# Filler matmuls on the tensor engine ahead of the input transposes of the first attention phase

A Trainium2 kernel in raw Bass, reviewed for correctness before it was run.

## The reference

~~~python
import numpy as np
import jax
import jax.numpy as jnp
def _softmax(x, axis=-1):
    return jax.nn.softmax(x, axis=axis)
def _gelu(x):
    return jax.nn.gelu(x, approximate=True)
def _silu(x):
    return jax.nn.silu(x)
def _sigmoid(x):
    return jax.nn.sigmoid(x)
def _layernorm(x, axis=-1, eps=1e-05):
    m = jnp.mean(x, axis=axis, keepdims=True)
    v = jnp.var(x, axis=axis, keepdims=True)
    return (x - m) / jnp.sqrt(v + eps)
def _scatter_add(tgt, idx, src, axis=0):
    return tgt.at[idx].add(src)
def _segment_sum(src, seg, n):
    return jax.ops.segment_sum(src, seg, n)
kernel_name = 'mk_flamingo_gated_d2_seqx_r8_370c61'
def setup_inputs(seed: int=0):
    np.random.seed(seed)
    _w = jnp.asarray
    def _rec_inputs():
        import jax
        import jax.numpy as jnp
        _rk = jax.random.key(seed)
        x = -0.0002928 + 1 * jax.random.normal(jax.random.fold_in(_rk, 1), (64, 64, 128), jnp.float32)
        _lenS = 64 - jax.random.randint(jax.random.fold_in(_rk, 7), (64,), 0, max(1, 64 // 4) + 1, jnp.int32)
        _lenS2 = 64 - jax.random.randint(jax.random.fold_in(_rk, 8), (64,), 0, max(1, 64 // 4) + 1, jnp.int32)
        _ctx_1024P = jax.random.normal(jax.random.fold_in(_rk, 11), (64, 16, 128), jnp.float32)
        _ctx_1024c = jax.random.dirichlet(jax.random.fold_in(_rk, 511), 0.3 * jnp.ones((16,), jnp.float32), (64, 64))
        _ctx_1024t = jnp.einsum('bsk,bkd->bsd', _ctx_1024c, _ctx_1024P)
        _ctx_1024t = _ctx_1024t * jax.lax.rsqrt(jnp.mean(jnp.square(_ctx_1024t)) + 1e-12) * 0.953939
        ctx_1024 = -1.39393e-06 + 0.999914 * (_ctx_1024t + 0.3 * jax.random.normal(jax.random.fold_in(_rk, 611), (64, 64, 128), jnp.float32))
        _g = jax.random.normal(jax.random.fold_in(_rk, 9001), (2, 2), jnp.float32)
        _g = jnp.sign(_g) * jnp.maximum(jnp.abs(_g), 1.0) + (_g == 0) * 1.0
        g_xattn = _g[0]
        g_ffn = _g[1]
        return (x, ctx_1024, g_xattn, g_ffn)
    x, ctx_1024, g_xattn, g_ffn = _rec_inputs()
    def _L0_xattn_setup():
        import jax, jax.numpy as jnp
        import numpy as np
        B, T, D, H = (2, 256, 128, 16)
        DH = D // H
        key = jax.random.key(seed)
        ks = jax.random.split(key, 11)
        s = 1.0 / np.sqrt(D)
        return {'q': jax.random.normal(ks[0], (B, T, D), jnp.float32), 'k': jax.random.normal(ks[1], (B, T, D), jnp.float32), 'v': jax.random.normal(ks[2], (B, T, D), jnp.float32), 'wq_w': jax.random.normal(ks[3], (D, D), jnp.float32) * s, 'wq_b': jnp.zeros((D,), jnp.float32), 'wk_w': jax.random.normal(ks[4], (D, D), jnp.float32) * s, 'wk_b': jnp.zeros((D,), jnp.float32), 'wv_w': jax.random.normal(ks[5], (D, D), jnp.float32) * s, 'wv_b': jnp.zeros((D,), jnp.float32), 'wo_w': jax.random.normal(ks[6], (D, D), jnp.float32) * s, 'wo_b': jnp.zeros((D,), jnp.float32)}
    _L0_xattn_all = _L0_xattn_setup()
    _L0_xattn_in = {k: v for k, v in _L0_xattn_all.items() if k in ('wq_w', 'wq_b', 'wk_w', 'wk_b', 'wv_w', 'wv_b', 'wo_w', 'wo_b')}
    del _L0_xattn_all
    def _L0_ffn_setup():
        import jax, jax.numpy as jnp
        import numpy as np
        E = 8
        TOP_K = 2
        DIM = 128
        HID = 256
        key = jax.random.key(seed)
        k1, k2, k3, k4, k5 = jax.random.split(key, 5)
        s = 0.02
        x = jax.random.normal(k1, (2, 256, DIM), dtype=jnp.float32)
        Wg = jax.random.normal(k2, (DIM, E), dtype=jnp.float32) * s
        W1 = jax.random.normal(k3, (E, DIM, HID), dtype=jnp.float32) * s
        W2 = jax.random.normal(k4, (E, DIM, HID), dtype=jnp.float32) * s
        W3 = jax.random.normal(k5, (E, HID, DIM), dtype=jnp.float32) * s
        return {'x': x, 'Wg': Wg, 'W1': W1, 'W2': W2, 'W3': W3}
    _L0_ffn_all = _L0_ffn_setup()
    _L0_ffn_in = {k: v for k, v in _L0_ffn_all.items() if k in ('Wg', 'W1', 'W2', 'W3')}
    del _L0_ffn_all
    def _L1_xattn_setup():
        import jax, jax.numpy as jnp
        import numpy as np
        B, L_ENC, L_DEC, D = (16, 64, 128, 128)
        key = jax.random.key(seed)
        k1, k2, k3, k4, k5, k6 = jax.random.split(key, 6)
        encoder_hc = jax.random.normal(k1, (B, L_ENC, D), dtype=jnp.float32)
        decoder_hq = jax.random.normal(k2, (B, L_DEC, D), dtype=jnp.float32)
        w_sim = jax.random.normal(k3, (3 * D,), dtype=jnp.float32) * 0.02
        b_sim = jax.random.normal(k4, (1,), dtype=jnp.float32) * 0.02
        W_qv = jax.random.normal(k5, (4 * D, D), dtype=jnp.float32) * 0.02
        b_qv = jax.random.normal(k6, (D,), dtype=jnp.float32) * 0.02
        return {'encoder_hc': encoder_hc, 'decoder_hq': decoder_hq, 'w_sim': w_sim, 'b_sim': b_sim, 'W_qv': W_qv, 'b_qv': b_qv}
    _L1_xattn_all = _L1_xattn_setup()
    _L1_xattn_in = {k: v for k, v in _L1_xattn_all.items() if k in ('w_sim', 'b_sim', 'W_qv', 'b_qv')}
    del _L1_xattn_all
    def _L1_ffn_setup():
        import jax, jax.numpy as jnp
        import numpy as np
        E = 8
        K = 2
        R = 64
        ALPHA = 128.0
        SCALING = ALPHA / R
        key = jax.random.key(seed)
        k0, k1, k2, k3 = jax.random.split(key, 4)
        B, S, D = (4, 512, 128)
        x = jax.random.normal(k0, (B, S, D), jnp.float32)
        Wg = jax.random.normal(k1, (E, D), jnp.float32) * 0.02
        bg = jnp.zeros((E,), jnp.float32)
        W1 = jax.random.normal(k2, (E, R, D), jnp.float32) * (1.0 / np.sqrt(D))
        W2 = jax.random.normal(k3, (E, D, R), jnp.float32) * 0.02
        return {'x': x, 'Wg': Wg, 'bg': bg, 'W1': W1, 'W2': W2}
    _L1_ffn_all = _L1_ffn_setup()
    _L1_ffn_in = {k: v for k, v in _L1_ffn_all.items() if k in ('Wg', 'bg', 'W1', 'W2')}
    del _L1_ffn_all
    return {'x': x, 'ctx_1024': ctx_1024, 'g_xattn': g_xattn, 'g_ffn': g_ffn, 'L0_xattn_wq_w': _L0_xattn_in['wq_w'], 'L0_xattn_wq_b': _L0_xattn_in['wq_b'], 'L0_xattn_wk_w': _L0_xattn_in['wk_w'], 'L0_xattn_wk_b': _L0_xattn_in['wk_b'], 'L0_xattn_wv_w': _L0_xattn_in['wv_w'], 'L0_xattn_wv_b': _L0_xattn_in['wv_b'], 'L0_xattn_wo_w': _L0_xattn_in['wo_w'], 'L0_xattn_wo_b': _L0_xattn_in['wo_b'], 'L0_ffn_Wg': _L0_ffn_in['Wg'], 'L0_ffn_W1': _L0_ffn_in['W1'], 'L0_ffn_W2': _L0_ffn_in['W2'], 'L0_ffn_W3': _L0_ffn_in['W3'], 'L1_xattn_w_sim': _L1_xattn_in['w_sim'], 'L1_xattn_b_sim': _L1_xattn_in['b_sim'], 'L1_xattn_W_qv': _L1_xattn_in['W_qv'], 'L1_xattn_b_qv': _L1_xattn_in['b_qv'], 'L1_ffn_Wg': _L1_ffn_in['Wg'], 'L1_ffn_bg': _L1_ffn_in['bg'], 'L1_ffn_W1': _L1_ffn_in['W1'], 'L1_ffn_W2': _L1_ffn_in['W2']}
def reference(x, ctx_1024, g_xattn, g_ffn, L0_xattn_wq_w, L0_xattn_wq_b, L0_xattn_wk_w, L0_xattn_wk_b, L0_xattn_wv_w, L0_xattn_wv_b, L0_xattn_wo_w, L0_xattn_wo_b, L0_ffn_Wg, L0_ffn_W1, L0_ffn_W2, L0_ffn_W3, L1_xattn_w_sim, L1_xattn_b_sim, L1_xattn_W_qv, L1_xattn_b_qv, L1_ffn_Wg, L1_ffn_bg, L1_ffn_W1, L1_ffn_W2):
    import jax
    import jax.numpy as jnp
    def _L0_xattn_ref(q, k, v, wq_w, wq_b, wk_w, wk_b, wv_w, wv_b, wo_w, wo_b):
        import jax, jax.numpy as jnp
        import numpy as np
        B, T, D, H = (2, 256, 128, 16)
        DH = D // H
        b, t, d = q.shape
        wq = (q @ wq_w.T + wq_b).reshape(b, t, H, DH)
        wk = (k @ wk_w.T + wk_b).reshape(b, t, H, DH)
        wv = (v @ wv_w.T + wv_b).reshape(b, t, H, DH)
        scores = jnp.einsum('bthd,bshd->bhts', wq, wk) / jnp.sqrt(jnp.float32(DH))
        probs = jax.nn.softmax(scores, axis=-1)
        attn = jnp.einsum('bhts,bshd->bthd', probs, wv)
        attn = attn.reshape(b, t, d)
        return attn @ wo_w.T + wo_b
    def _L0_ffn_ref(x, Wg, W1, W2, W3):
        import jax, jax.numpy as jnp
        import numpy as np
        E = 8
        TOP_K = 2
        DIM = 128
        HID = 256
        B, T, C = x.shape
        xf = x.reshape(-1, C)
        logits = xf @ Wg
        top_w, top_i = jax.lax.top_k(logits, TOP_K)
        top_w = jax.nn.softmax(top_w, axis=-1)
        one_hot = jax.nn.one_hot(top_i, E, dtype=xf.dtype)
        combine = jnp.einsum('nk,nke->ne', top_w, one_hot)
        h = jnp.einsum('nc,ech->enh', xf, W1)
        g = jnp.einsum('nc,ech->enh', xf, W2)
        y = jnp.einsum('enh,ehc->enc', jax.nn.silu(h) * g, W3)
        out = jnp.einsum('enc,ne->nc', y, combine)
        return out.reshape(B, T, C)
    def _L1_xattn_ref(encoder_hc, decoder_hq, w_sim, b_sim, W_qv, b_qv):
        import jax, jax.numpy as jnp
        import numpy as np
        B, L_ENC, L_DEC, D = (16, 64, 128, 128)
        d = encoder_hc.shape[-1]
        w1, w2, w3 = (w_sim[:d], w_sim[d:2 * d], w_sim[2 * d:])
        Sim = (encoder_hc @ w1)[:, :, None] + (decoder_hq @ w2)[:, None, :] + jnp.einsum('bid,bjd->bij', encoder_hc * w3, decoder_hq) + b_sim[0]
        A = jax.nn.softmax(Sim, axis=2)
        hq_hat = jnp.einsum('bij,bjd->bid', A, decoder_hq)
        Batt = jax.nn.softmax(jnp.max(Sim, axis=2), axis=1)
        hc_bar = jnp.einsum('bi,bid->bd', Batt, encoder_hc)[:, None, :]
        hc_hat = jnp.broadcast_to(hc_bar, encoder_hc.shape)
        feats = jnp.concatenate([encoder_hc, hq_hat, encoder_hc * hq_hat, encoder_hc * hc_hat], axis=-1)
        hcq = feats @ W_qv + b_qv
        return hcq
    def _L1_ffn_ref(x, Wg, bg, W1, W2):
        import jax, jax.numpy as jnp
        import numpy as np
        E = 8
        K = 2
        R = 64
        ALPHA = 128.0
        SCALING = ALPHA / R
        orig_shape = x.shape
        D = orig_shape[-1]
        xf = x.reshape(-1, D)
        logits = xf @ Wg.T + bg
        top_gates, top_idx = jax.lax.top_k(logits, K)
        top_gates = jax.nn.softmax(top_gates, axis=-1)
        h = jax.nn.gelu(jnp.einsum('nd,erd->enr', xf, W1), approximate=False)
        eout = SCALING * jnp.einsum('enr,edr->ned', h, W2)
        sel = jnp.take_along_axis(eout, top_idx[:, :, None], axis=1)
        out = jnp.sum(top_gates[:, :, None] * sel, axis=1)
        return out.reshape(orig_shape)
    x = x + jnp.tanh(g_xattn[0]) * _L0_xattn_ref(_layernorm(x, axis=-1), ctx_1024, ctx_1024, L0_xattn_wq_w, L0_xattn_wq_b, L0_xattn_wk_w, L0_xattn_wk_b, L0_xattn_wv_w, L0_xattn_wv_b, L0_xattn_wo_w, L0_xattn_wo_b)
    x = x + jnp.tanh(g_ffn[0]) * _L0_ffn_ref(_layernorm(x, axis=-1), L0_ffn_Wg, L0_ffn_W1, L0_ffn_W2, L0_ffn_W3)
    x = x + jnp.tanh(g_xattn[1]) * _L1_xattn_ref(_layernorm(x, axis=-1), ctx_1024, L1_xattn_w_sim, L1_xattn_b_sim, L1_xattn_W_qv, L1_xattn_b_qv)
    x = x + jnp.tanh(g_ffn[1]) * _L1_ffn_ref(_layernorm(x, axis=-1), L1_ffn_Wg, L1_ffn_bg, L1_ffn_W1, L1_ffn_W2)
    return x
_drawn_inputs = setup_inputs
def setup_inputs(seed=0):
    import zlib
    import numpy as np
    out = dict(_drawn_inputs(seed))
    spreads = {'g_ffn': (-1.0, 0.6),
     'L0_xattn_wq_b': (0.0, 0.36),
     'L0_xattn_wk_b': (0.0, 2.0),
     'L0_xattn_wv_b': (0.0, 0.1),
     'L0_xattn_wo_b': (0.0, 0.1),
     'L1_ffn_bg': (0.0, 0.302)}
    factors = {'L0_ffn_Wg': 8.0,
     'L0_ffn_W1': 8.0,
     'L0_ffn_W2': 7.874,
     'L0_ffn_W3': 7.968,
     'L1_xattn_w_sim': 7.428,
     'L1_xattn_b_qv': 7.847}
    for name, (base, spread) in spreads.items():
        noise = np.random.default_rng([zlib.crc32(name.encode()), seed]).standard_normal(out[name].shape)
        drawn = base * np.exp(spread * noise) if base else spread * noise
        out[name] = jnp.asarray(drawn.astype(out[name].dtype))
    for name, factor in factors.items():
        out[name] = (out[name] * factor).astype(out[name].dtype)
    return out
~~~

## The kernel before

This version passed the check below.

Parts that the change does not touch are left out, as marked.

~~~python
from contextlib import ExitStack
import numpy as np
import concourse.bass as bass
from concourse import mybir
F32 = mybir.dt.float32
BF16 = mybir.dt.bfloat16
F32R = mybir.dt.float32r
U32 = mybir.dt.uint32
ACT = mybir.ActivationFunctionType
ALU = mybir.AluOpType
AX = mybir.AxisListType.X
P = 128
D = 128
L = 64
NH = 16
DH = D // NH
NG = 4
HG = NH // NG
E = 8
HID = 256
R = 64
SCALING = 2.0
TOKENS = 64 * L
EPS = 1e-5
HALVES = 2
REGION = TOKENS + P
ROWS = E * REGION + E * P
TURN = 8
PACK = 10
RK = 2 * P + 2 * E
TB = RK + 4 * E
PAIRS = 2 * TOKENS // P
NB = PAIRS + E - 1
NBF = PAIRS // HALVES - (E - 1)
NBH = PAIRS // HALVES + E
NW = NBF - PACK + 1
NS = 3 * E
WRITTEN = {1: "a_x", 2: "c_sum", 3: "c_x"}
WRITES = {1: 1, 2: 2, 3: 1}
FAR = -1e30
CH = TOKENS // P
UA = CH // 2
UH = UA // HALVES
UT = UH + 3
U4 = CH // 4
UG = U4 // HALVES
S_BANK, OWN_BANK = (7, 3), (3, 7)
LG_FIRST = 2
X_FIRST = (0, 4, 12, 20, CH)
stats_units = {0: 0, 1: U4, 2: U4 + UA, 3: 0}
gated = {1: 0, 3: UA}
TAIL = 16
CTX = 22
COMB = 53
KEPT = UA // 4
BQ, BK, BV, W1S, W2S, W3S = range(6)
C_ID, C_KM, C_VM, C_IO, C_BI, C_UP, C_RG, C_RC, C_TR, C_P, C_RW, C_RE, C_ST, C_BD = (
    0, 128, 132, 134, 142, 144, 272, 280, 288, 352, 353, 354, 356, 380)
C_N = C_BD + 2 * NB
R_BO, R_BQV, R_BG = 0, 128, 256
R_N = 264
# ... lines 62 to 89 left out
def flamingo(nc, x, ctx_tok, ctx_t, wq, wk, wv, wo, cols, rows, gates, consts, far,
             f0_wg, f0_w12, f0_w3, wqv, f1_wg, f1_w1, f1_w2, out):
    with ExitStack() as stack:
        def sb(name, shape, dt=F32):
            return stack.enter_context(nc.sbuf_tensor(name, shape, dt))
        def sem(name):
            return stack.enter_context(nc.semaphore(name))
# ... lines 97 to 120 left out
        QK = sb("QK", [P, U4, 4 * P])
        QT = QK[:, 0, :].rearrange("p (s t) -> p s t", s=2)
# ... lines 123 to 126 left out
        PT = sb("PT", [P, NG, 512])
# ... lines 128 to 237 left out
        bank = [stack.enter_context(nc.psum_tensor(f"bank{i}", [P, 512], F32)) for i in range(8)]
        sent = nc.dram_tensor("sent", (ROWS, D), F32, kind="Internal").ap()
        done = nc.dram_tensor("done", (NB * P, D), F32, kind="Internal").ap()
# ... lines 241 to 257 left out
        START_AT_ONE = {
# ... lines 259 to 1251 left out
                        moments(2, u, 4)
                if t == COMB + 7:
                    norm(0, 4, xn[:, 0], "c_ln", 2)
                if t == NB - 4:
                    c_bm(0)
                    c_bsub(0)
                if t == NB - 3:
                    norm(1, 4, xn[:, 1], "c_ln", 2)
            moments(2, 2, 4)
            c_rsm(0, 0)
            c_bs(0)
            c_br(0)
            c_wrow(0)
            c_wbd(0)
            c_rmx(1)
            c_nmx(1)
            c_ehq(0)
            c_hcs(0)
            c_ehc(0, 0)
            both(3, 0)
            def d_gate(u, s, k):
                v.wait_ge(S("d_gelu"), 1 + u * 4 + (k + 1))
                if k == 0:
                    v.wait_ge(S("cmb"), u + 1)
                wait(v, S("d_ht"), u * 4 + k)
                nc.vector.tensor_tensor(hgg[:, k % 2, :].rearrange("p (e r) -> p e r", r=R),
                                        hg[:, k % 2, :].rearrange("p (e r) -> p e r", r=R),
                                        cmb[:, s, k, :].unsqueeze(2).to_broadcast([P, E, R]), ALU.mult).then_inc(S("d_hgg"), 1)
            def d_acc(u, k):
                v.wait_ge(S("d_y"), 1 + u * 4 + (k + 1))
                xk = xs[:, u * 4 + k, :]
                nc.vector.tensor_tensor(xk, bank[(6, 0)[k % 2]][:, 0:D], xk, ALU.add).then_inc(S("d_x"), 1)
            def d_share(u):
                v.wait_ge(S("oh"), UA + u * 2 + 2)
                v.wait_ge(S("w"), u * 2 + 2)
                for h, w in enumerate((w1g, w2g)):
                    nc.vector.tensor_tensor(oh[:, h], oh[:, h], w[:].unsqueeze(2).to_broadcast([P, 4, E]), ALU.mult).then_inc(S("ohw"), 1)
            def d_cmb(u, s):
                v.wait_ge(S("ohw"), u * 2 + 2)
                nc.vector.tensor_tensor(cmb[:, s], oh[:, 0], oh[:, 1], ALU.add).then_inc(S("cmb"), 1)
            def weigh(u):
                as_float(u)
                one_hot(u)
                denominator(u)
                inverse(u)
                first_weight(u)
                second_weight(u)
                d_share(u)
                d_cmb(u, u % 2)
            def choose(u):
                b = bank[OWN_BANK[u // UG] if u % UG else LG_FIRST]
                logits(3, u, 4, b[:, 0:4 * E].rearrange("p (c e) -> p c e", e=E))
                largest(3, u, 4)
                experts(3, u, 4)
            back_in = {0: 3, UG - 2: 4, UG: 7}
            def it_c(u, end):
                s, was, first = u % 2, u > end - UG, end - UG
                if u + 1 == end:
                    choose(first)
                if was:
                    c_x(u - 1, 1 - s)
                if u + 1 < end:
                    c_rsm(u + 1, 1 - s)
                    c_bm(u + 1)
                    c_bsub(u + 1)
                if u + 2 < end:
                    v.wait_ge(S("c_hc"), u + 1)
                    norm(u + 2, 4, xn[:, s], "c_ln", 2)
                if u + 2 == end:
                    v.wait_ge(S("c_hc"), u + 1)
                    norm(first, 4, xn[:, 0], "d_ln", 3)
                if u + 1 < end:
                    c_bs(u + 1)
                    c_br(u + 1)
                    c_wrow(u + 1)
                if u in back_in and u != 0:
                    both(back_in[u], 0)
                if was:
                    sums(3, u - 1, 4)
                if u == 0:
                    both(3, 1)
                if u + 1 < end:
                    c_wbd(u + 1)
                if was:
                    moments(3, u - 1, 4)
                if u == 0:
                    sums(2, 3, 4)
                if u in back_in and u != 0:
                    both(back_in[u], 1)
                if u + 1 < end:
                    c_ehq(u + 1)
                if u + 2 < end:
                    c_rmx(u + 2)
                    c_nmx(u + 2)
                if u + 1 < end:
                    c_hcs(u + 1)
                    c_ehc(u + 1, 1 - s)
                if u == 0:
                    moments(2, 3, 4)
                if u == UG:
                    sums(2, 7, 4)
                    moments(2, 7, 4)
            def it_d(u, end):
                s, nxt, into_c = u % 2, u + 1 < end, u + 1 == end < U4
                d_gate(u, s, 1)
                if u + 2 < end:
                    v.wait_ge(S("d_xt"), u + 1)
                    norm(u + 2, 4, xn[:, s], "d_ln", 3)
                elif end < U4:
                    v.wait_ge(S("d_xt"), u + 1)
                    norm(u + 2, 4, xn[:, s], "c_ln", 2)
                if u > end - UG:
                    d_acc(u - 1, 3)
                if u == UG - 2:
                    comb(5, 1, 0)
                d_gate(u, s, 2)
                if nxt:
                    choose(u + 1)
                if u == UG - 2:
                    comb(5, 1, 1)
                    sums(2, 5, 4)
                    moments(2, 5, 4)
                if into_c:
                    c_rmx(end)
                    c_nmx(end)
                d_gate(u, s, 3)
                if nxt:
                    as_float(u + 1)
                d_acc(u, 0)
                if into_c:
                    c_rsm(end, 0)
                    comb(6, 0, 0)
                    comb(6, 0, 1)
                if nxt:
                    one_hot(u + 1)
                    denominator(u + 1)
                    inverse(u + 1)
                    first_weight(u + 1)
                d_acc(u, 1)
                if nxt:
                    second_weight(u + 1)
                    d_share(u + 1)
                    d_cmb(u + 1, 1 - s)
                    d_gate(u + 1, 1 - s, 0)
                if u == UG - 3:
                    comb(5, 0, 0)
                    comb(5, 0, 1)
                if into_c:
                    c_bm(end)
                    c_bsub(end)
                d_acc(u, 2)
                if into_c:
                    d_acc(u, 3)
                    c_bs(end)
                    c_br(end)
                    c_wrow(end)
                    c_wbd(end)
                    c_rmx(end + 1)
                    c_nmx(end + 1)
                    comb(6, 1, 0)
                    comb(6, 1, 1)
                    c_ehq(end)
                    c_hcs(end)
                    c_ehc(end, 0)
                    sums(2, 6, 4)
                    moments(2, 6, 4)
                elif not nxt:
                    d_acc(u, 3)
            for end in (UG, U4):
                first = end - UG
                for u in range(first, end):
                    it_c(u, end)
                v.wait_ge(S("c_hc"), end)
                norm(first + 1, 4, xn[:, 1], "d_ln", 3)
                weigh(first)
                c_x(end - 1, 1)
                d_gate(first, 0, 0)
                sums(3, end - 1, 4)
                moments(3, end - 1, 4)
                if first == 0:
                    sums(2, UG, 4)
                    moments(2, UG, 4)
                for u in range(first, end):
                    it_d(u, end)
        @block.tensor
        def _(pe):
            start_at_one(pe, "tensor")
            mm = nc.tensor.matmul
            pe.wait_ge(prep, 7)
            mm(bank[7][:, 0:D], bvb[:], wo_s[:], start=True, stop=True).then_inc(prep_pe, 1)
            def transposes(done, dst, src, n):
                for c in range(n):
                    last = nc.tensor.transpose(dst[:, P * c:P * (c + 1)], src(c), ident)
                last.then_inc(S(done), 1)
            def unread(b, n):
                for _ in range(n):
                    mm(bank[b][:], onb[:], rbias[:, 1:2, :].to_broadcast([P, 4, D]), start=True, stop=True)
            def a_xt(u, s):
                pe.wait_ge(S("a_ln"), u + 1)
                wait(pe, S("a_qks"), u)
                transposes("a_xt", bank[4], lambda c: xn[:, s, c, :], 2)
            def a_v(u, s):
                pe.wait_ge(S("a_nrm"), 1 + u)
                for b in range(4):
                    for e in range(2):
                        last = mm(bank[5][L * e:L * (e + 1), L * b:L * (b + 1)], cT[:, s, L * b:L * (b + 1)],
                                  wv_eo[:, e, :], start=True, stop=True)
                last.then_inc(S("a_v"), 1)
            def a_qk(u, s):
                pe.wait_ge(S("a_xts"), u + 1)
                pe.wait_ge(ld_cT[s], (u - s) * 8 + 16)
                mm(bank[4][:, 0:2 * P], wq_s[:], xT[:, 0, 0:2 * P], start=True, stop=True)
                mm(bank[4][:, 2 * P:4 * P], wk_s[:], cT[:, s, 0:2 * P], start=True, stop=True).then_inc(S("a_qk"), 1)
            def a_s(u, s, first):
                if first == 0:
                    pe.wait_ge(S("a_qks"), u + 1)
                wait(pe, S("a_sub"), u * 4 + first)
                for p in range(2):
                    for g in range(2):
                        rows_g = slice(32 * (first + g), 32 * (first + g + 1))
                        for b in range(2):
                            t = P * p + L * b
                            last = mm(bank[g][L * b:L * (b + 1), 256 * p:256 * (p + 1)], QT[rows_g, s, t:t + L],
                                      Kb[rows_g, s, :, t:t + L], start=True, stop=True)
                        if p == 1:
                            last.then_inc(S("a_s"), 1)
            def a_pt(u, s, g):
                pe.wait_ge(S("a_exp"), u * 4 + (g + 1))
                wait(pe, S("a_pts"), u * 4 + g)
                transposes("a_pt", bank[6 + g % 2], lambda c: Pr[:, s, g, P * c:P * (c + 1)], 4)
            def a_pv(u, s, g):
                pe.wait_ge(S("a_pts"), 1 + u * 4 + (g + 1))
                if g == 0:
                    pe.wait_ge(S("a_vs"), u + 1)
                for p in range(2):
                    for h in range(2):
                        for b in range(2):
                            m = (p * 8 + 2 * g + h) * 18
                            c = P * (2 * p + h) + L * b
                            last = mm(bank[5][L * b:L * (b + 1), m:m + 18], PT[:, g, c:c + L],
                                      Vb[:, s, 2 * p + b, 2 * g + h, :], start=True, stop=True)
                if g == NG - 1:
                    last.then_inc(S("a_pv"), 1)
            def a_at(u):
                pe.wait_ge(S("a_nrm"), 1 + u + 1)
                pe.wait_ge(S("a_x"), 1 + u)
                transposes("a_at", bank[2], lambda c: att[:, D * c:D * (c + 1)], 2)
            def a_y(u):
                if isinstance(u, int) and u == 0:
                    pe.wait_ge(S("rbias"), 1)
                pe.wait_ge(S("a_ats"), u + 1)
                mm(bank[2][:, 2 * P:4 * P], onb[:], rbias[:, 0:1, :].to_broadcast([P, 2, D]), start=True, stop=False, skip_group_check=True)
                for c in range(2):
                    last = mm(bank[2][:, P * (2 + c):P * (3 + c)], attT[:, P * c:P * (c + 1)], wo_s[:],
                              start=False, stop=True, skip_group_check=True)
                last.then_inc(S("a_y"), 1)
            def r_x(w, s):
                pe.wait_ge(S("r_ln"), w + 1)
                pe.wait_ge(S("r_run"), w + 1)
                rows = xr_end if isinstance(w, int) and w == UA - 1 else xr[:, s]
                transposes("r_xt", bank[3], lambda c: rows[:, c, :], 2)
            def r_lg(w):
                pe.wait_ge(S("r_xts"), w + 1)
                for c in range(2):
                    last = mm(bank[3][:, 2 * P + E * c:2 * P + E * (c + 1)], xT[:, 1, P * c:P * (c + 1)], f0g_s[:], start=True, stop=True)
                last.then_inc(S("lgp"), 1)
            def r_rank(w):
                pe.wait_ge(S("r_m"), w + 1)
                of = [bank[3][:, RK + E * c:RK + E * (c + 1)] for c in range(3)]
                mm(of[0], upb[:], chosen[:, 0, :], start=True, stop=True)
                mm(of[1], onb[:], chosen[:, 0, :], start=True, stop=False)
                mm(of[1], upb[:], chosen[:, 1, :], start=False, stop=True)
                mm(of[2], onb[:], chosen[:, 0, :], start=True, stop=False)
                mm(of[2], onb[:], chosen[:, 1, :], start=False, stop=True).then_inc(S("r_rank"), 1)
            def t_row(h):
                n, blocks = NW if h == 0 else NB - NW, ((0, NBF), (NBF, NB))[h]
                m = blocks[1] - blocks[0]
                pe.wait_ge(S("t_col"), h + 1)
                mm(bank[3][0:1, TB:TB + m], first_row[:, h:h + 1], cst[:, C_ID + blocks[0]:C_ID + blocks[1]], start=True, stop=True)
                for k in range(2):
                    w = C_BD + k * NB + h * NW
                    last = mm(bank[3][0:1, TB + m + n * k:TB + m + n * (k + 1)], en[:, h:h + 1], cst[:, w:w + n], start=True, stop=True)
                last.then_inc(S("t_row"), 1)
            pe.wait_ge(S("r_prep"), 1)
            pe.wait_ge(ld_f0g, 16)
            def it_a(u, s):
                if has(u):
                    a_pt(u, s, 0)
                    a_pt(u, s, 1)
                if isinstance(u, int) and u == UT + 1:
                    pe.wait_ge(S("table"), 1)
                if has(u - 3):
                    r_rank(u - 3)
                if has(u + 2):
                    a_xt(u + 2, s)
                if has(u - 1):
                    a_at(u - 1)
                if has(u):
                    a_v(u, s)
                if has(u + 1):
                    a_s(u + 1, 1 - s, 0)
                if has(u - 2):
                    r_x(u - 2, s)
                if has(u):
                    a_pt(u, s, 2)
                    a_pt(u, s, 3)
                if has(u - 1):
                    a_y(u - 1)
                if has(u + 2):
                    a_qk(u + 2, s)
                if has(u - 2):
                    r_lg(u - 2)
                if has(u + 1):
                    a_s(u + 1, 1 - s, 2)
                if has(u):
                    a_pv(u, s, 0)
                    a_pv(u, s, 1)
                    a_pv(u, s, 2)
                    a_pv(u, s, 3)
                if isinstance(u, int) and u == UT:
                    pe.wait_ge(S("lgs"), u - 1)
                    t_row(0)
            pipelined(pe, it_a, -3, 3, UT, UA)
            pe.wait_ge(S("table"), 1)
            pe.wait_ge(ld_f0, 32)
            pe.wait_ge(S("w12_l"), E)
            words = {}
            def block_of(turn):
                return max(TURN * turn - 3, 0)
            def load_word(turn):
                if block_of(turn) >= NW:
                    pe.wait_ge(S("table"), 2)
                t = block_of(turn)
                words[turn] = pe.value_load(table[0:1, 0, t:t + 1], min_val=0, max_val=E ** PACK - 1)
            def expert(t, behind):
                turn = t // TURN
                return (words[turn] >> (3 * (t - behind - block_of(turn)))) & (E - 1)
            def b_step(t):
                q, first, last = t % TURN, min(t, TURN), NB - 1 - t
                k = q % 2
                if last >= 0:
                    pe.wait_ge(ld_b[q % 4], (t - q % 4) * 4 + 16)
                    if first >= 1:
                        pe.wait_ge(S("b_xls"), t)
                    transposes("b_xt", bank[4], lambda c: xb[:, q % 4, :], 1)
                if first >= 1 and last >= -1:
                    e = expert(t, 1)
                    pe.wait_ge(S("b_xls"), t)
                    high, low = (w[:, bass.ds(e, 1), :].rearrange("p e n -> p (e n)") for w in (f0w12_h, f0w12_l))
                    mm(bank[1 - k][:], xbh[:, 1 - k, :], high, start=True, stop=False)
                    mm(bank[1 - k][:], xbh[:, 1 - k, :], low, start=False, stop=False)
                    mm(bank[1 - k][:], xbl[:, 1 - k, :], high, start=False, stop=True).then_inc(S("b_hg"), 1)
                if q == TURN // 2 and t + TURN // 2 <= NB + 2:
                    load_word(t // TURN + 1)
                if first >= 2 and last >= -2:
                    pe.wait_ge(S("b_act"), t - 1)
                    if first >= 3:
                        pe.wait_ge(S("b_ats"), t - 2)
                    transposes("b_at", bank[6], lambda c: act[:, k, P * c:P * (c + 1)], 2)
                if first >= 3:
                    e = expert(t, 3)
                    pe.wait_ge(S("b_ats"), t - 2)
                    if first >= 4:
                        pe.wait_ge(S("b_ys"), t - 3)
                    else:
                        pe.wait_ge(S("a_x"), 1 + UA)
                    for j in range(2):
                        last_mm = mm(bank[2][:, 0:D], aT[:, 1 - k, j, :],
                                     f0w3_s[:, bass.ds(e, 1), j, :].rearrange("p e n -> p (e n)"), start=j == 0, stop=j == 1)
                    last_mm.then_inc(S("b_y"), 1)
            load_word(0)
            for t in range(4 * TURN):
                b_step(t)
                if t == 0:
                    r_rank(UA - 3)
                    a_at(UA - 1)
                if t == 1:
                    r_x(UA - 2, (UA - 2) % 2)
                    a_y(UA - 1)
                if t == 2:
                    r_lg(UA - 2)
                if t == 4:
                    r_rank(UA - 2)
                if t == 5:
                    r_x(UA - 1, (UA - 1) % 2)
                if t == 6:
                    r_lg(UA - 1)
                if t == 9:
                    r_rank(UA - 1)
                if t == 17:
                    t_row(1)
            pe.wait_ge(prep, 10)
            def c_xt(u, s):
                pe.wait_ge(S("c_ln"), u + 1)
                transposes("c_xt", bank[5], lambda c: xn[:, s, c, :], 4)
            def c_s(u, s):
                pe.wait_ge(ld_cC, 32 * U4)
                pe.wait_ge(S("c_e3"), u + 1)
                wait(pe, S("c_exp"), u)
                b = bank[S_BANK[u // UG]]
                mm(b[:], farb[:, 0:P], farb[:, P:5 * P], start=True, stop=False, skip_group_check=True)
# ... lines 1653 to 1722 left out
            for t in range(4 * TURN, NB + 3):
# ... lines 1724 to 1731 left out
                if t == NB - 2:
                    c_xt(1, 1)
            unread(6, 6)
            c_s(1, 1)
            c_pt(0, 0)
# ... lines 1737 to 1769 left out
            def it_d(u, end):
# ... lines 1771 to 1797 left out
                if into_c:
# ... lines 1799 to 1803 left out
                    c_hc(end, 0)
                    unread(2, 4)
                    pe.wait_ge(S("d_x"), 1 + 4 * end)
            pe.wait_ge(ld_f1, 48)
            for end in (UG, U4):
                for u in range(end - UG, end):
                    it_c(u, end)
                unread(4, 4)
                pe.wait_ge(S("c_x"), 1 + end)
                for u in range(end - UG, end):
                    it_d(u, end)
def kernel(**inputs):
# ... lines 1816 to 1843 left out
    args = {n: nc.dram_tensor(n + "_dram", v.shape, mybir.dt.from_np(v.dtype), kind="ExternalInput").ap()
            for n, v in arrays.items()}
    args["out"] = nc.dram_tensor("out_dram", (TOKENS, D), F32, kind="ExternalOutput").ap()
# ... lines 1847 to 1850 left out
~~~

## The change

The change keeps the tensor engine's array busy in the first attention phase, so that its clock is less likely to fall back to half rate while it waits on other engines. Two full-bank matmuls whose results nobody reads are issued by the existing helper `unread` into bank 4, just before `a_xt` transposes the normalised tokens into that bank. They come after the waits that free the bank, and the transposes and `a_qk` then overwrite what they leave.

~~~diff
--- before.py
+++ after.py
@@ -1448,8 +1448,9 @@
                     mm(bank[b][:], onb[:], rbias[:, 1:2, :].to_broadcast([P, 4, D]), start=True, stop=True)
             def a_xt(u, s):
                 pe.wait_ge(S("a_ln"), u + 1)
                 wait(pe, S("a_qks"), u)
+                unread(4, 2)
                 transposes("a_xt", bank[4], lambda c: xn[:, s, c, :], 2)
             def a_v(u, s):
                 pe.wait_ge(S("a_nrm"), 1 + u)
                 for b in range(4):
~~~

## The check

The check is the build for the chip, then a run in the instruction-level simulator with its race detector on. The run must end, and the outputs must be finite and agree with the reference within bounds. The ways it can end:

A. it passes
B. a data race: two accesses to the same memory (SBUF, PSUM or DRAM) that nothing orders, a PSUM bank conflict among them
C. a semaphore race: a wait that different increments can meet, or an increment or clear that is not ordered with a wait and can change what the wait sees
D. deadlock or hang: instructions wait on each other for ever, whether the build finds the cycle, the simulator stops, or the run times out
E. NaN or inf turns up in an output or on the way
F. wrong values: finite, but they differ from the reference by more than the check allows
G. a read of memory that was never written or still holds another tile's data, or an access out of bounds
H. the build refuses the kernel: no space, an operand or instruction that the hardware rules do not allow, or a check of the builder such as low-precision accumulation
I. the chip stops the program with an error

## The review, before the run

The only new instructions are two matmuls per call of `a_xt`. Each writes all 512 columns of bank 4 and reads `onb[:]` and `rbias[:, 1:2, :]`. No semaphore is incremented or waited on by them.

**Bank 4 as destination: safe.** The old transposes wrote columns 0 to 255; the fillers also cover 256 to 511, where `a_qk` leaves K. The call sits behind `wait(pe, S("a_qks"), u)`. In `a_s` the tensor engine uses both `QT` and `Kb` after one wait, `pe.wait_ge(S("a_qks"), u + 1)`. So that semaphore must already stand for both evacuations. The old transposes also shared the bank with any late reader of K, so a missing order there would already have been a bank conflict.

**Order inside the bank: safe.** Fillers, transposes and `a_qk` are all on the tensor engine. `a_qk` waits for `a_xts` before overwriting. Later users such as `b_xt` and `unread(4, 4)` come after the phase.

**Accumulation bits: safe.** The fillers carry `start=True, stop=True`. The transposes overwrite, and both `a_qk` matmuls carry `start=True`. No accumulation group is open in bank 4.

**Counts and deadlock: safe.** No increment moves. The body also works in the rolled part of `pipelined(pe, it_a, -3, 3, UT, UA)`, since the filler operands do not depend on `u`.

**Shapes and build rules: safe.** The same matmul form is already used by `unread(6, 6)` and `unread(4, 4)`.

**Operands: the doubtful place.** Elsewhere `unread` runs only after `pe.wait_ge(prep, 10)`, long after the first attention phase. Here the first call is `a_xt(0, s)` in `it_a(-2)`. By then the tensor engine has waited for:
- `prep` at 7
- `r_prep` at 1
- `ld_f0g` at 16
- `a_ln` at 1

The wait that names `rbias` is in `a_y`: `if isinstance(u, int) and u == 0: pe.wait_ge(S("rbias"), 1)`. `a_y(0)` is issued in `it_a(1)`. Before it come `a_xt(0)`, `a_xt(1)`, `a_xt(2)` and `a_xt(3)`, since `a_xt(u + 2)` precedes `a_y(u - 1)` in the same trip. So eight fillers read `rbias` before the wait that guards it.

`rbias` very likely depends on this engine's own preparation. `mm(bank[7][:, 0:D], bvb[:], wo_s[:], ...)` increments `prep_pe`, and another engine then folds the product into the output bias. That happens after `prep` reached 7, so the 7 cannot cover it.

For `a_xt(0)`, `a_ln` would help only if the engine that signals it finished `rbias` before the first norm. An explicit `rbias` wait three trips later suggests that it did not.

Row 1 holds the second block's bias and may be written separately. If that is one of the first seven `prep` steps, the read is ordered. If it is among steps 8 to 10 or under `rbias`, it may not be. The hidden preparation code decides this. `onb` has the same question in milder form: its first old use is also `a_y(0)`, although `prep` or `r_prep` may cover it.

That the result is discarded does not help, because an unordered read still counts as a race. If the read comes before the write, it picks up what the memory held before. The transposes and `a_qk` would overwrite what the fillers make of it, so wrong output values are unlikely.

**Numerics:** unchanged if the reads are legal.

Least trust: the read of `rbias[:, 1:2, :]` by the fillers of `a_xt(0)` to `a_xt(3)`, ahead of `S("rbias")`. The repair would be to move that wait, and any `prep` count needed, ahead of `pipelined`, or to use operands already covered by `prep` at 7.

Chances: A 25%, B 53%, C 1%, D 2%, E 9%, F 1%, G 7%, H 1%, I 1%.

Forecast: B

## The result

The version failed with a data race.

~~~text
RaceCondition: Single-core race (core 0)
WRITE(rbias) without proper synchronization with prior op READ(rbias) which is PE instruction #3, but this WRITE is only synchronized with PE instructions through #1.
Prior Instruction I-6595 :  PE Matmult out=[dt.float32@bank4_set:[[512, 128], [1, 512]]] in=[dt.bfloat16@rbias_set+128:[[256, 128], [0, 4], [1, 128]], dt.bfloat16@onb_set:[[128, 128], [1, 128]]] start_tensor_calc=True stop_tensor_calc=True tile_size=(128, 128) tile_position=(0, 0) 
Current Instruction I-3637 : DVE TensorCopy wait:S[rpart]>=5 out=[dt.bfloat16@rbias_set:[[256, 1], [1, 256]]] in=[dt.bfloat16@rpart_set:[[768, 1], [1, 256]]] 
~~~

## The repair

A later version passed the same check. Against the failing version:

~~~diff
--- before.py
+++ after.py
@@ -1443,19 +1443,20 @@
                 for c in range(n):
                     last = nc.tensor.transpose(dst[:, P * c:P * (c + 1)], src(c), ident)
                 last.then_inc(S(done), 1)
             def unread(b, n):
                 for _ in range(n):
                     mm(bank[b][:], onb[:], rbias[:, 1:2, :].to_broadcast([P, 4, D]), start=True, stop=True)
             def a_xt(u, s):
                 pe.wait_ge(S("a_ln"), u + 1)
                 wait(pe, S("a_qks"), u)
-                unread(4, 2)
+                if not isinstance(u, int) or u >= 2:
+                    unread(4, 2)
                 transposes("a_xt", bank[4], lambda c: xn[:, s, c, :], 2)
             def a_v(u, s):
                 pe.wait_ge(S("a_nrm"), 1 + u)
                 for b in range(4):
                     for e in range(2):
                         last = mm(bank[5][L * e:L * (e + 1), L * b:L * (b + 1)], cT[:, s, L * b:L * (b + 1)],
                                   wv_eo[:, e, :], start=True, stop=True)
                 last.then_inc(S("a_v"), 1)
             def a_qk(u, s):
~~~

## Why

The fault is the added line `unread(4, 2)` in `a_xt`. The helper it calls reads `onb[:]` and `rbias[:, 1:2, :]` on the tensor engine. For at least one of the early calls nothing orders that read against the vector engine's write of `rbias`.

**The two accesses.** The tool names a `Matmult` with output `bank4_set:[[512, 128], [1, 512]]` and inputs `rbias_set+128` and `onb_set`. That is the filler: 512 columns of bank 4, row 1 of `rbias`, all 128 partitions. The other access is a vector-engine `TensorCopy` that carries the wait `S[rpart]>=5` and writes `rbias_set:[[256, 1], [1, 256]]`. These are both rows of `rbias` in partition 0, so they overlap the filler's read there.

**Why nothing orders them.** The copy is synchronised with the tensor engine "through #1", and the read is "#3". In the printed tensor program the first matmul is `mm(bank[7][:, 0:D], bvb[:], wo_s[:], ...)`, which increments `prep_pe`. The next two matmuls are the fillers of `a_xt(0)`. `a_xt(0)` is reached in `it_a(-2)`, the first trip with valid work, through `if has(u + 2)`. If the tool counts tensor work from 1, #1 is the preparation product and #3 the second filler of `a_xt(0)`. That fits, but the message does not state its base.

On that reading the chain to the copy runs through the preparation product and no further. In the other direction, the tensor engine has passed `prep` at 7, `r_prep`, `ld_f0g` and `a_ln` at 1. None of them stands for the finished `rbias`. The wait that does, `pe.wait_ge(S("rbias"), 1)`, is in `a_y(0)`, issued in `it_a(1)`.

Before the change this was harmless. The first tensor read of `rbias` was in `a_y(0)`, behind that wait.

**The repair.** One line removes the fault: `if not isinstance(u, int) or u >= 2:`. It drops the four fillers of `a_xt(0)` and `a_xt(1)`, so the early reads no longer exist. For those calls it is a cure by omission. No ordering is added. Fillers with a register `u` stay, as do those with a Python `u` of 2 or more.

The fillers of `a_xt(2)` and `a_xt(3)` still come before `a_y(0)` and its wait. `a_xt(u + 2)` runs in `it_a(0)` and `it_a(1)`, and in the latter it stands above `a_y(u - 1)`. Since the repaired version passed, some wait that the tensor engine has passed by then must order them after the copy: one at the top of `a_xt`, on `a_ln` or `a_qks`, or an earlier one, such as those on `a_xts`, `a_exp` or `a_pts` in `a_qk` and `a_pt`. One possible way is that the copy precedes the third `a_ln` increment. The quoted code does not show which wait carries the order, and no line at the filler states it.

The destination bank, the start and stop flags, the transposes and every semaphore count have nothing to do with the failure.

**Not settled.** Only one pair is reported. Whether the fillers of `a_xt(1)` also race, or `u >= 1` would have been enough, was not run. Nor is it shown what partition 0 of `rbias` held when the filler read it.

## On a chip

Probably only the checker objects. The filler does not write `rbias`, and what it leaves in bank 4 is overwritten: columns 0 to 255 by the transposes, then all 512 by the two `a_qk` matmuls with `start=True`, which overwrite by the Trainium skill's page "PSUM — Partial Sum Buffer". This rests on the code and that page; no chip run is shown.

## The review in hindsight

The review named both the cause and the letter. The deciding step was to follow the fillers' operands instead of stopping at the destination bank: it found `pe.wait_ge(S("rbias"), 1)` in `a_y`, counted that `a_y(0)` comes only in `it_a(1)`, and saw `a_xt(0)` to `a_xt(3)` ahead of it. It also reasoned rightly that `rbias` depends on the `prep_pe` product, so that `prep` at 7 cannot cover it.

Two points were looser. "So eight fillers read `rbias` before the wait that guards it" is true of the code order, but it leaves the impression that all eight are unordered. The passing repair keeps four of them, so another wait covers those.

The first of its two proposed repairs, to move the `rbias` wait "ahead of `pipelined`", was offered without a deadlock check. If the vector engine reaches its copy into `rbias` only after steps that need early results of `it_a`, the tensor engine would wait before producing them. That variant was not run. Leaving out the earliest fillers, as the repair does, avoids the question.

## What to carry to other kernels

When a helper call is moved to an earlier place, check its source operands as well as its destination: find the wait that used to precede their first read on that engine, and see whether the new place still lies behind it. A matmul whose result nobody reads still reads its operands, and the race detector counts that read. In a software-pipelined loop, count the prologue trips one by one, because the first ones can run before constants that later trips take for granted are ready.
